# A change to a kernel

A Trainium2 kernel in raw Bass. Each change is traced through the code before it is run; then its result is given, and at the end why.

## The inputs

From the reference program:

~~~python
kernel_name = 'mk_flamingo_gated_d1_seqx_r8_be3f0d'
~~~

The reference program's inputs, by name, type and shape:

~~~text
x: float32 [128, 64, 128]
ctx_1024: float32 [128, 64, 128]
itok_BxS_8_8191: int32 [128, 64]
itok_BxS2_1_8191: int32 [128, 64]
mask_BxSxS2_if1: int32 [128, 64, 64]
g_xattn: float32 [1]
g_ffn: float32 [1]
L0_xattn_W_q: float32 [128, 128]
L0_xattn_W_k: float32 [128, 128]
L0_xattn_W_v: float32 [128, 128]
L0_xattn_W_o: float32 [128, 128]
L0_ffn_gamma: float32 [128]
L0_ffn_beta: float32 [128]
L0_ffn_w_q: float32 [2048, 128]
L0_ffn_keys: float32 [8, 32, 2, 128]
L0_ffn_key_in: float32 [1024, 128]
L0_ffn_key_out: float32 [1024, 128]
~~~

## The kernel

This version passes the check below. Parts that the changes do not touch are left out, as marked.

~~~python
import concourse.bass as bass
from concourse import mybir
from contextlib import ExitStack
import numpy as np
F32 = mybir.dt.float32
BF16 = mybir.dt.bfloat16
F16 = mybir.dt.float16
I32 = mybir.dt.int32
U16 = mybir.dt.uint16
ALU = mybir.AluOpType
ACT = mybir.ActivationFunctionType
AX = mybir.AxisListType
P = 128
B, S, D = 128, 64, 128
T = B * S // P
H, HD = 16, 8
HG = H // 4
HP = H // 2
XPIECE = 8
FH, NK, K8 = 8, 32, 8
LO = NK * NK // P
QROWS, KROWS = 9, 6
ROWS = QROWS + KROWS
G4 = 4
NG = T // G4
PAIRS = [(a, b) for a in range(K8) for b in range(K8) if (a + 1) * (b + 1) <= K8]
NC = len(PAIRS)
BLOCKS = [(0, slice(0, 1), slice(0, 8)), (8, slice(1, 2), slice(0, 4)), (12, slice(2, 4), slice(0, 2)),
          (16, slice(4, 8), slice(0, 1))]
HALF = P // 2
Q32 = P // 4
MASKED = -1.0e30
EPS = 1e-5
W_SCALE = 2.0 ** 14
W2_SCALE = 2.0 ** 11
QK_SCALE = 2.0 ** 4
SCORE = QK_SCALE ** 2
SLOPES = [float(np.float32((2.0 ** (-8.0 / H)) ** i)) for i in range(1, H + 1)]
def bf16_parts(v):
    out, rest = [], np.asarray(v, np.float32)
    for _ in range(3):
        top = (rest.view(np.uint32) & np.uint32(0xFFFF0000)).view(np.float32)
        out.append(top)
        rest = rest - top
    return out
def shape_constants():
    s = bf16_parts(-np.asarray(SLOPES, np.float32) * np.float32(SCORE))
    slope_rows = np.stack([np.repeat(s[j], S) for _ in range(3) for j in range(3)])
    of_batch = np.zeros((KROWS, P), np.float32)
    of_batch[0:3, 0:S] = 1.0
    of_batch[3:6, S:P] = 1.0
    return np.ascontiguousarray(slope_rows, np.float32), of_batch
def wait(eng, sem, value):
    if not (isinstance(value, int) and value <= 0):
        eng.wait_ge(sem, value)
def steps(eng, body, n, lead=2, tail=2):
    for i in range(lead):
        body(i, i // 2, i % 2)
    with eng.Fori(lead // 2, (n - tail) // 2) as j:
        for par in range(2):
            body(2 * j + par, j, par)
    for i in range(n - tail, n):
        body(i, i // 2, i % 2)
def group_steps(eng, body):
    for i in range(2 * G4):
        body(i, 0, i)
    with eng.Fori(1, NG // 2 - 1) as j:
        for u in range(2 * G4):
            body(2 * G4 * j + u, j, u)
    for u in range(2 * G4):
        body(T - 2 * G4 + u, NG // 2 - 1, u)
def known(i):
    return isinstance(i, int)
class Chain:
    def __init__(self, eng, sem, start=0):
        self.eng, self.sem, self.base, self.n = eng, sem, start, 0
    def at(self, base):
        self.base, self.n = base, 0
    def add(self, ins):
        self.n += 1
        ins.then_inc(self.sem, 1)
    def settle(self, but=0):
        wait(self.eng, self.sem, self.base + self.n - but)
    def link(self, ins):
        self.add(ins)
        self.settle()
def rows(ap, count):
    s = list(ap.shape)
    return ap.unsqueeze(len(s)).broadcast_to(s + [count])
def gated_block(nc, x, ctx, qpos, kpos, mask, g_x, g_f, wq, wk, wv, wo, gamma, beta, w_ffn, keys,
# ... lines 91 to 95 left out
    krows_d = nc.dram_tensor("krows_d", (B, 3, H * S), BF16, kind="Internal").ap()
    qrows_d = nc.dram_tensor("qrows_d", (B, 3, 3, S), BF16, kind="Internal").ap()
    q_d = nc.dram_tensor("q_d", (2, P, 2, G4 * P), F16, kind="Internal").ap()
    k_d = nc.dram_tensor("k_d", (2, P, 2, G4 * P), F16, kind="Internal").ap()
# ... lines 100 to 102 left out
    with es:
        def sb(name, shape, dt=F32):
            return es.enter_context(nc.sbuf_tensor(name, shape, dt))[:]
        def sem(name):
            return es.enter_context(nc.semaphore(name))
        X = sb("X", [P, T, D])
        ZT = sb("ZT", [P, T * P])
# ... lines 110 to 121 left out
        A = sb("A", [P, 2, P, HALF], F16)
        WORDS = 24576
        AR = sb("AR", [P, WORDS])
        def carver(area, total, start=0):
            at = [start]
            def carve(shape, dt=F32):
# ... lines 128 to 134 left out
                if len(shape) > 2:
                    names = "abcd"[:len(shape) - 1]
                    v = v.rearrange(f"p ({' '.join(names)}) -> p {' '.join(names)}",
                                    **{c: shape[1 + q] for q, c in enumerate(names)})
                return v
            return carve, at
        carve, _ = carver(AR, WORDS)
        WqT = carve([P, HG, 4, HD])
# ... lines 143 to 153 left out
        QHL = carve([P, 2, G4 * P], F16)
        KHL = carve([P, 2, G4 * P], F16)
# ... lines 156 to 159 left out
        E = carve([P, H, S])
        ET = carve([P, HP, P])
# ... lines 162 to 166 left out
        wnat = zcarve([P, 4, D])
        wfn = A.rearrange("p a v t -> p (a v t)").bitcast(F32)[:, 0:2 * FH * D].rearrange("p (m d) -> p m d", d=D)
        keyn = zcarve([P, 2, 2, D])
        keyT = zcarve([P, 2, 2, P])
# ... lines 171 to 178 left out
        brow_b = zcarve([KROWS, P], BF16)
        carve, at = carver(AR, WORDS)
        iota = carve([P, P, HALF], F16)
        iotaL = carve([P, LO, P], F16)
# ... lines 183 to 185 left out
        w2 = carve([P, T // 2, P], F16)
        shared = at[0]
        zb = [carve([P, 4, D]) for _ in range(2)]
        xs = [carve([P, P]) for _ in range(2)]
        sim = [carve([P, 2, FH, NK]) for _ in range(2)]
        s8 = [carve([P, 2, FH, K8]) for _ in range(2)]
        i8 = carve([P, 2, G4 * FH, K8], U16)
        i8f = carve([P, 2, G4 * FH, K8], F16)
        cand = [carve([P, FH, NC]) for _ in range(2)]
        ccode = carve([P, G4 * FH, NC], F16)
        val = carve([P, G4 * FH, K8])
        pk = carve([P, G4 * FH, K8], U16)
        planes = carve([P, NC, G4 * FH, K8], F16)
        wgt = carve([P, G4 * FH, K8])
        wnorm = carve([P, G4 * FH, K8])
        wsum = carve([P, G4 * FH])
        codeT = carve([P, 2, P], U16)
        codeHL = carve([P, 2, 2, P], U16)
        wRest = carve([P, 2, P])
        wFull = carve([P, 2, P])
        carve, at = carver(AR, WORDS, shared)
        Bm = [carve([P, 2, 2, LO, P], F16) for _ in range(2)]
        oh = carve([P, 2, LO, P], F16)
        GG = [carve([P, LO, 2, P]) for _ in range(2)]
# ... lines 210 to 212 left out
        PS = es.enter_context(nc.psum_tensor("PS", [P, 8, 512], F32))[:]
        in_w, in_p = sem("in_w"), sem("in_p")
        in_m = [sem(f"in_m{n}") for n in range(2)]
        in_x = [sem(f"in_x{n}") for n in range(T // XPIECE)]
        ids, zeros, const_rows, prep = sem("ids"), sem("zeros"), sem("const_rows"), sem("prep")
        w_T, w_T_sb, w2_ps, w2_sb, gates_ok = (sem(n) for n in ("w_T", "w_T_sb", "w2_ps", "w2_sb", "gates_ok"))
        parts_ok, parts_out, std_in, std_out = (sem(n) for n in ("parts_ok", "parts_out", "std_in", "std_out"))
        ctx_in = [sem(f"ctx_in{n}") for n in range(2)]
        rows_in = [sem(f"rows_in{n}") for n in range(2)]
        xn_ready, x_T, c_T, x_T_sb, c_T_sb = (sem(n) for n in ("xn_ready", "x_T", "c_T", "x_T_sb", "c_T_sb"))
        q_wr, k_wr, qk_in = sem("q_wr"), sem("k_wr"), sem("qk_in")
        q_ps, k_ps, v_ps, q_hi, k_hi, q_sb, k_sb, v_sb = (
            sem(n) for n in ("q_ps", "k_ps", "v_ps", "q_hi", "k_hi", "q_sb", "k_sb", "v_sb"))
        mask_ok, shifted, probs = (sem(n) for n in ("mask_ok", "shifted", "probs"))
        e_T, e_T_sb, av_ok, attn_ok = (sem(n) for n in ("e_T", "e_T_sb", "av_ok", "attn_ok"))
        attn_T, attn_T_sb, wo_ok, x2_ok, stat_ok = (
            sem(n) for n in ("attn_T", "attn_T_sb", "wo_ok", "x2_ok", "stat_ok"))
        dve0, dve1, dve2 = (sem(f"dve{n}") for n in range(3))
        z_ok, z_T, z_sb, z_stat, bn_ok = (sem(n) for n in ("z_ok", "z_T", "z_sb", "z_stat", "bn_ok"))
        xs_ok, sim_ps, sim_sb = (sem(n) for n in ("xs_ok", "sim_ps", "sim_sb"))
        idx_ok, val_ok, ccode_ok, planes_ok, diff_ok, exp_ok, rsum_ok = (
            sem(n) for n in ("idx_ok", "val_ok", "ccode_ok", "planes_ok", "diff_ok", "exp_ok", "rsum_ok"))
        picks_ok, picks_T, picks_sb, split_ok, hl_ok, w_ok, rest_ok, oh_zero = (
            sem(n) for n in ("picks_ok", "picks_T", "picks_sb", "split_ok", "hl_ok", "w_ok", "rest_ok", "oh_zero"))
        iota_ok = sem("iota_ok")
        picks_hot = sem("picks_hot")
        planes_last = sem("planes_last")
        z_act, shift_ok = sem("z_act"), sem("shift_ok")
        a_ok, p_ps, p2_sb, pt_ok, g_ok = (sem(n) for n in ("a_ok", "p_ps", "p2_sb", "pt_ok", "g_ok"))
        o_ps, gel_sb, f_ps, y_ok = (sem(n) for n in ("o_ps", "gel_sb", "f_ps", "y_ok"))
        row_tile, poolc = sem("row_tile"), sem("poolc")
        oh_ok, lo_hot = sem("oh_ok"), sem("lo_hot")
        y_out = [sem(f"y_out{n}") for n in range(2)]
        def placed(gi, part):
            two = PS[:, 2 * (gi % 2):2 * (gi % 2) + 2, :].rearrange("p b n -> p (b n)")
            return two.rearrange("p (t a c l) -> p l a c t", a=2, c=2, l=LO)[:, :, :, part, :]
        block = es.enter_context(nc.Block())
        @block.sync
        def _(sp):
            sp.dma_start(posI[:, 0, :], qpos).then_inc(in_p, 16)
            sp.dma_start(posI[:, 1, :], kpos).then_inc(in_p, 16)
            sp.dma_start(srow_f, slope_rows).then_inc(in_p, 16)
            sp.dma_start(brow_f, of_batch).then_inc(in_p, 16)
            for n, w in enumerate((wq, wk, wv, wo)):
                sp.dma_start(wnat[:, n, :], w).then_inc(in_w, 16)
            sp.dma_start(gates[:, 0:1], g_x.unsqueeze(0).broadcast_to([P, 1])).then_inc(in_w, 16)
            sp.dma_start(gates[:, 1:2], g_f.unsqueeze(0).broadcast_to([P, 1])).then_inc(in_w, 16)
            sp.dma_start(bn[:, 0:1], gamma.unsqueeze(1)).then_inc(in_w, 16)
            sp.dma_start(bn[:, 1:2], beta.unsqueeze(1)).then_inc(in_w, 16)
            sp.dma_start(wfn, w_ffn.rearrange("(m p) d -> p m d", p=P)).then_inc(in_w, 16)
            for a in range(2):
# ... lines 264 to 266 left out
            def load_ctx(n, par):
                wait(sp, c_T, n - 1)
                sp.dma_start(cb[par], ctx_t[:, bass.ds(G4 * n, G4), :]).then_inc(ctx_in[par], 16)
            def load_x(n):
                sp.dma_start(X[:, n:n + XPIECE, :], x_t[:, n:n + XPIECE, :]).then_inc(in_x[n // XPIECE], 16)
# ... lines 272 to 285 left out
            def load_rows(i, par):
                wait(sp, row_tile, 4 * i - 4)
                sp.dma_start(rrow[par][QROWS:ROWS, :], krows_t[i, :, :]).then_inc(rows_in[par], 16)
                sp.dma_start(lrow[par][0:QROWS, :].rearrange("r (c q) -> r c q", c=2), qrows_t[i, :, :, :]).then_inc(rows_in[par], 16)
            def parts_to_dram(n, par):
                wait(sp, q_sb, n + 1)
                sp.nop(nofuse=True)
                wait(sp, qk_in, 128 * n)
                sp.dma_start(q_d[par], QHL).then_inc(q_wr, 16)
                wait(sp, k_sb, n + 1)
                sp.dma_start(k_d[par], KHL).then_inc(k_wr, 16)
            def copies_back(n, par):
                wait(sp, row_tile, 16 * (n - 1))
                sp.nop(nofuse=True)
                for sem_wr, src, dst, part in ((q_wr, q_d, Qp, (0, 0, 1, 1)), (k_wr, k_d, Kp, (0, 1, 0, 1))):
                    wait(sp, sem_wr, 16 * (n + 1))
                    for c in range(4):
                        sp.dma_start(dst[par][c:P:4], src[par].rearrange("(g p) a t -> a p g t", g=HG)[part[c]]).then_inc(qk_in, 16)
# ... lines 304 to 308 left out
            def load(i, j, u):
                q, s = 2 * j + u // G4, u % G4
                if not (known(i) and i + 2 >= T):
                    load_rows(i + 2, u % 2)
                if s == 0 and not (known(q) and q + 2 >= NG):
                    load_ctx(q + 2, u // G4)
                if s == 0 and not (known(q) and q + 1 >= NG):
                    parts_to_dram(q + 1, 1 - u // G4)
                if s == 1 and not (known(q) and q + 1 >= NG):
                    copies_back(q + 1, 1 - u // G4)
            group_steps(sp, load)
            def store(p, j, par):
                wait(sp, y_ok, p + 1)
                sp.dma_start(out_t[:, bass.ds(2 * p, 2), :], yb[par]).then_inc(y_out[par], 16)
# ... lines 323 to 326 left out
        def _(pool):
            pool.memset(idf, 0.0).then_inc(ids, 1)
            pool.memset(idb, 0.0).then_inc(ids, 1)
            pool.memset(idh, 0.0).then_inc(ids, 1)
            pool.wait_ge(ids, 3)
            for m in (idf, idb, idh):
                pool.affine_select(out=m, in_=m, compare_op=ALU.not_equal, fill=1.0, base=0,
                                   pattern=[[-1, P]], channel_multiplier=1).then_inc(ids, 1)
            pool.memset(Vall, 0.0).then_inc(zeros, 1)
            pool.wait_ge(zeros, 1)
            for h2 in range(2):
                pool.memset(Vall[64 * h2:64 * h2 + 64, :, h2, HD:HD + 1], 1.0).then_inc(zeros, 1)
            pool.wait_ge(x2_ok, T)
            pool.iota(iota, pattern=[[1, P], [0, HALF]], base=0, channel_multiplier=0,
                      allow_small_or_imprecise_dtypes=True).then_inc(iota_ok, 1)
            pool.iota(iotaL, pattern=[[1, LO], [0, P]], base=0, channel_multiplier=0,
                      allow_small_or_imprecise_dtypes=True).then_inc(iota_ok, 1)
            pool.memset(planes, 0.0).then_inc(iota_ok, 1)
            pool.wait_ge(iota_ok, 3)
            def weight_rest(g):
                wait(pool, picks_sb, g + 1)
                pool.nop(nofuse=True)
                pool.tensor_tensor(wRest, wFull, w1[:, bass.ds(2 * g, 2), :], ALU.subtract).then_inc(rest_ok, 1)
            def codes_of_picks(g):
                wait(pool, picks_hot, g + 1)
                wait(pool, ccode_ok, g + 1)
                pool.nop(nofuse=True)
                for c, (a, b) in enumerate(PAIRS):
                    k0 = (a + 1) * (b + 1) - 1
                    last = pool.tensor_tensor(planes[:, c, :, k0:K8], planes[:, c, :, k0:K8],
                                              rows(ccode[:, :, c], K8 - k0), ALU.mult)
                last.then_inc(planes_ok, 1)
            def candidates(g, first=False, final=False):
                if not first:
                    weight_rest(g - 1)
                wait(pool, idx_ok, G4 * g + G4)
                pool.nop(nofuse=True)
                pool.tensor_scalar(i8f[:, 0], i8[:, 0], float(NK), 1.0, ALU.mult, ALU.mult).then_inc(poolc, 1)
                pool.tensor_copy(i8f[:, 1], i8[:, 1]).then_inc(poolc, 1)
                wait(pool, poolc, 2 * g + 2)
                wait(pool, planes_ok, g)
                for at, ra, rb in BLOCKS:
                    na, nb = ra.stop - ra.start, rb.stop - rb.start
                    last = pool.tensor_tensor(ccode[:, :, at:at + na * nb].rearrange("p t (a b) -> p t a b", a=na),
                                              rows(i8f[:, 0, :, ra], nb),
                                              i8f[:, 1, :, rb].unsqueeze(2).broadcast_to([P, G4 * FH, na, nb]), ALU.add)
                last.then_inc(ccode_ok, 1)
                wait(pool, val_ok, g + 1)
                wait(pool, picks_ok, g)
                pool.tensor_tensor(wgt, val, rows(val[:, :, 0], K8), ALU.subtract).then_inc(diff_ok, 1)
                if not final:
                    codes_of_picks(g)
                wait(pool, rsum_ok, g + 1)
                wait(pool, picks_T, g)
                pool.tensor_tensor(wnorm, wgt, rows(wsum, K8), ALU.mult).then_inc(picks_ok, 1)
            candidates(0, first=True)
            candidates(1)
            with pool.Fori(2, T // G4 - 1) as g:
                candidates(g)
            candidates(T // G4 - 1, final=True)
            weight_rest(T // G4 - 1)
            pool.wait_ge(picks_T, T // G4)
            pool.wait_ge(split_ok, T // G4)
            pool.wait_ge(hl_ok, T // G4)
            pool.wait_ge(w_ok, T // G4)
            pool.memset(oh, 0.0).then_inc(oh_zero, 1)
            def lo_hots(p, buf, q):
                wait(pool, oh_ok, p + 1)
                wait(pool, p_ps, 4 * p + 2 * q - 6)
                pool.nop(nofuse=True)
                toks = slice(HALF * q, HALF * q + HALF)
                for part, w in enumerate((w1, w2)):
                    last = pool.tensor_tensor(Bm[buf][:, :, part, :, toks], oh[:, :, :, toks],
                                              w[:, bass.ds(p, 1), toks].unsqueeze(1).broadcast_to([P, 2, LO, HALF]), ALU.mult)
                last.then_inc(lo_hot, 1)
            def weigh(p, par, gi):
                wait(pool, pt_ok, 4 * p + gi + 1)
                wait(pool, gel_sb, 4 * p + 4)
                g = GG[par][:, :, :, Q32 * gi:Q32 * gi + Q32]
                pool.tensor_tensor(g, g, Pt[gi % 2], ALU.mult).then_inc(g_ok, 1)
            lo_hots(0, 0, 0)
            lo_hots(0, 0, 1)
            def step(p, j, par):
                more = not (isinstance(p, int) and p == T // 2 - 1)
                weigh(p, par, 0)
                weigh(p, par, 1)
                if more:
                    lo_hots(p + 1, 1 - par, 0)
                weigh(p, par, 2)
                weigh(p, par, 3)
                if more:
                    lo_hots(p + 1, 1 - par, 1)
            steps(pool, step, T // 2)
        @block.scalar
        def _(act):
# ... lines 422 to 425 left out
            def x_out(n):
                wait(act, x_T, n + 1)
                wait(act, q_ps, n)
                act.activation(xT, PS[:, 1, :], ACT.Copy).then_inc(x_T_sb, 1)
            def c_out(n):
                wait(act, c_T, n + 1)
                wait(act, v_ps, 2 * n)
                src = PS[:, 2, :].rearrange("p (t k) -> p t k", k=S)
                act.activation(cT.rearrange("p t b c k -> p (t b) c k"), src.unsqueeze(2).broadcast_to([P, 2 * G4, 2, S]),
                               ACT.Copy).then_inc(c_T_sb, 1)
            def q_high(n):
                wait(act, q_ps, n + 1)
                wait(act, q_wr, 16 * n)
                act.activation(QHL[:, 0], PS[:, 1, :], ACT.Copy).then_inc(q_hi, 1)
            def k_high(n):
                wait(act, k_ps, n + 1)
                wait(act, k_wr, 16 * n)
                act.activation(KHL[:, 0], PS[:, 2, :], ACT.Copy).then_inc(k_hi, 1)
            def v_out(n, gpar, pair):
                wait(act, v_ps, 2 * n + pair + 1)
                wait(act, av_ok, 4 * n - 4)
                for h2 in range(2):
                    r = slice(64 * h2, 64 * h2 + 64)
                    src = PS[r, 1, :].rearrange("p (m a d) -> p m a d", a=2, d=HD)[:, :, h2, :]
                    m0 = (gpar * G4 + 2 * pair) * 2 * HP
                    last = act.activation(Vall[r, m0:m0 + 4 * HP, h2, 0:HD], src, ACT.Copy)
                last.then_inc(v_sb, 1)
            def attn_out(i):
                wait(act, attn_T, i + 1)
                wait(act, wo_ok, i)
                act.activation(aT, PS[:, 0, 0:P], ACT.Copy).then_inc(attn_T_sb, 1)
# ... lines 457 to 469 left out
            def step(i, j, u):
# ... lines 471 to 474 left out
                for n in range(2):
# ... lines 476 to 478 left out
                    if s == 0 and next1:
                        (k_high if n else q_high)(q + 1)
                if not (known(i) and i < 2):
                    attn_out(i - 2)
# ... lines 483 to 495 left out
            def normalise2(c, par):
                wait(act, z_T, c - 1)
                for k in range(2, 4):
                    i = 4 * c + k
                    last = act.activation(zb[par][:, k:k + 1, :], X[:, bass.ds(i, 1), :], ACT.Identity,
                                          bias=lnt[:, 0, bass.ds(i, 1)], scale=rstd[:, bass.ds(i, 1)])
                last.then_inc(z_act, 1)
            act.wait_ge(shift_ok, 1)
            normalise2(0, 0)
            def z_out(c, j, par):
                if not (isinstance(c, int) and c == T // 4 - 1):
                    normalise2(c + 1, 1 - par)
                wait(act, z_T, c + 1)
                act.activation(ZT[:, bass.ds(c * 512, 512)], PS[:, par, :], ACT.Copy).then_inc(z_sb, 1)
# ... lines 510 to 514 left out
            def picks_out(g):
                wait(act, picks_T, g + 1)
                wait(act, split_ok, g)
                wait(act, rest_ok, g)
                act.activation(codeT.rearrange("p a b -> p (a b)"), PS[:, 2, 0:256], ACT.Copy)
                weights = PS[:, 2, 256:512].rearrange("p (a b) -> p a b", a=2)
                act.activation(w1[:, bass.ds(2 * g, 2), :], weights, ACT.Copy, scale=W_SCALE)
                act.activation(wFull, weights, ACT.Copy, scale=W_SCALE).then_inc(picks_sb, 1)
            def lists_out(g):
                wait(act, split_ok, g + 1)
                act.activation(hi16[:, bass.ds(2 * g, 2), :], codeHL[:, 0], ACT.Copy)
                act.activation(lo16[:, bass.ds(2 * g, 2), :], codeHL[:, 1], ACT.Copy).then_inc(hl_ok, 1)
                wait(act, rest_ok, g + 1)
                act.activation(w2[:, bass.ds(2 * g, 2), :], wRest, ACT.Copy, scale=W2_SCALE).then_inc(w_ok, 1)
            def normed(i, par):
                wait(act, sim_ps, i - 1)
                act.activation(xs[par], ZT[:, bass.ds(i * P, P)], ACT.Identity, bias=bn[:, 6:7],
                               scale=bn[:, 5:6]).then_inc(xs_ok, 1)
            normed(0, 0)
            def exponentials(g):
                wait(act, diff_ok, g + 1)
                act.activation(wgt, wgt, ACT.Exp).then_inc(exp_ok, 1)
            def select(g, first=False, second=False, last=False):
                for k in range(G4):
                    i = G4 * g + k
                    if not (last and k == G4 - 1):
                        normed(i + 1, (k + 1) % 2)
                    wait(act, sim_ps, i + 1)
                    wait(act, idx_ok, i - 1)
                    act.activation(sim[k % 2].rearrange("p a h k -> p (a h k)"), PS[:, k % 2, :], ACT.Copy).then_inc(sim_sb, 1)
                    if not first:
                        if k == 1:
                            exponentials(g - 1)
                            if not second:
                                lists_out(g - 2)
                        if k == 3:
                            picks_out(g - 1)
# ... lines 552 to 560 left out
            def second_part(p, gi):
                n = 4 * p + gi
                wait(act, p_ps, n + 1)
                wait(act, pt_ok, n - 1)
                act.activation(p2[gi % 2], placed(gi, 1),
                               ACT.Copy, scale=1.0 / W2_SCALE).then_inc(p2_sb, 1)
            def gelu(p, par, k):
                m = 4 * p + k
                wait(act, o_ps, m + 1)
                wait(act, f_ps, p - 1)
                act.activation(GG[par][:, 2 * k:2 * k + 2].rearrange("p l h t -> p (l h t)"), PS[:, 4 + k % 2, :],
                               ACT.Gelu).then_inc(gel_sb, 1)
# ... lines 573 to 576 left out
            def step2(p, j, par):
                second_part(p, 2)
                second_part(p, 3)
                if not (isinstance(p, int) and p == T // 2 - 1):
                    for k in range(4):
                        gelu(p + 1, 1 - par, k)
                    second_part(p + 1, 0)
                    second_part(p + 1, 1)
            steps(act, step2, T // 2)
        @block.tensor
        def _(pe):
# ... lines 588 to 599 left out
            def inputs_T(n, par, loads):
                wait(pe, xn_ready, 4 * n + 4)
                wait(pe, q_sb, n)
                wait(pe, v_sb, 2 * n)
                for t in range(G4):
                    last = pe.transpose(PS[:, 1, t * P:t * P + P], xnb[:, t, :], idf)
                last.then_inc(x_T, 1)
                wait(pe, ctx_in[par], 16 * loads)
                wait(pe, k_sb, n)
                for t in range(G4):
                    last = pe.transpose(PS[:, 2, t * P:t * P + P], cb[par][:, t, :], idf)
                last.then_inc(c_T, 1)
            def project(n):
                wait(pe, x_T_sb, n + 1)
                pe.matmul(PS[:, 1, :], WqT.rearrange("p g r d -> p (g r d)"), xT, start=True, stop=True).then_inc(q_ps, 1)
                wait(pe, c_T_sb, n + 1)
                pe.matmul(PS[:, 2, :], WkT.rearrange("p g r d -> p (g r d)"), cT[:, :, :, 0, :], start=True,
                          stop=True).then_inc(k_ps, 1)
            def project_v(n, pair):
                wait(pe, c_T_sb, n + 1)
                wait(pe, q_sb, n + 1)
                wait(pe, v_sb, 2 * n + pair)
                for t in range(2):
                    for b in range(2):
                        last = pe.matmul(PS[:, 1, (2 * t + b) * P:(2 * t + b) * P + P],
                                         cT[:, 2 * pair + t, b].rearrange("p c k -> p (c k)"), WvT, start=True, stop=True)
                last.then_inc(v_ps, 1)
# ... lines 627 to 651 left out
            def probs_T(i):
                for n in range(2):
                    wait(pe, probs, 2 * i + n + 1)
                    wait(pe, e_T_sb, 2 * i + n - 1)
                    for c in range(4):
                        p = 4 * n + c
                        last = pe.transpose(PS[:, 5 + n, c * P:c * P + P],
                                            E[:, 2 * p:2 * p + 2, :].rearrange("p h k -> p (h k)"), idf)
                    last.then_inc(e_T, 1)
            def values(i, u):
                wait(pe, e_T_sb, 2 * i + 2)
                wait(pe, attn_ok, i)
                for p in range(HP):
                    for b in range(2):
                        last = pe.matmul(PS[64 * b:64 * b + 64, 7, 18 * p:18 * p + 18], ET[:, p, 64 * b:64 * b + 64],
                                         Vt[:, u // G4, u % G4, b, p], start=True, stop=True)
                last.then_inc(av_ok, 1)
            def attn_turn(i):
                wait(pe, attn_ok, i + 1)
                wait(pe, x2_ok, i)
                pe.transpose(PS[:, 0, 0:P], attn.rearrange("p h d -> p (h d)"), idf).then_inc(attn_T, 1)
            def attn_wo(i):
                wait(pe, attn_T_sb, i + 1)
                pe.matmul(PS[:, 0, P:2 * P], aT, WoT, start=True, stop=True).then_inc(wo_ok, 1)
# ... lines 676 to 718 left out
            def z_turn(c, j, par):
                wait(pe, z_ok, c + 1)
                wait(pe, z_act, c + 1)
                wait(pe, z_sb, c - 1)
                for k in range(4):
                    last = pe.transpose(PS[:, par, k * P:k * P + P], zb[par][:, k, :], idf)
                last.then_inc(z_T, 1)
# ... lines 726 to 728 left out
            def picks_turn(g):
# ... lines 730 to 732 left out
                else:
                    wait(pe, planes_ok, g + 1)
                for q in range(2):
                    cols = slice(16 * q, 16 * q + 16)
                    for c in range(NC):
                        pe.matmul(PS[:, 2, q * P:q * P + P], planes[:, c, cols, :].rearrange("p a b -> p (a b)"), idh,
                                  start=(c == 0), stop=(c == NC - 1))
                wait(pe, picks_ok, g + 1)
                for q in range(2):
                    cols = slice(16 * q, 16 * q + 16)
                    last = pe.transpose(PS[:, 2, 256 + q * P:256 + q * P + P],
                                        wnorm[:, cols, :].rearrange("p a b -> p (a b)"), idf)
                last.then_inc(picks_T, 1)
            def sims(g, first=False):
                for k in range(G4):
                    i = G4 * g + k
                    wait(pe, xs_ok, i + 1)
                    wait(pe, sim_sb, i - 1)
                    pe.matmul(PS[:, k % 2, :], xs[k % 2], W2, start=True, stop=True).then_inc(sim_ps, 1)
                    if k == 3 and not first:
                        picks_turn(g - 1)
# ... lines 754 to 759 left out
            def expert_in(p, par, k):
                m = 4 * p + k
                wait(pe, gel_sb, m - 1)
                for n in range(2):
                    last = pe.matmul(PS[:, 4 + k % 2, n * 256:n * 256 + 256], kinT[:, 2 * k + n, :],
                                     ZT[:, bass.ds(p * 256, 256)], start=True, stop=True)
                last.then_inc(o_ps, 1)
            def place(p, par, gi):
                q = gi // 2
                n = 4 * p + gi
                wait(pe, a_ok, 2 * p + q + 1)
                wait(pe, lo_hot, 2 * p + q + 1)
                wait(pe, pt_ok, n - 1)
                for t in range(Q32):
                    last = pe.matmul(PS[:, 2 * (gi % 2) + t // 16, 32 * (t % 16):32 * (t % 16) + 32],
                                     A[:, q, :, Q32 * (gi % 2) + t], Bm[par][:, :, :, :, Q32 * gi + t],
                                     start=True, stop=True)
                last.then_inc(p_ps, 1)
            def expert_out(p, par):
                wait(pe, g_ok, 4 * p + 4)
                wait(pe, y_ok, p)
                for half in range(2):
                    for l in range(LO):
                        last = pe.matmul(PS[:, 6, half * P:half * P + P], GG[par][:, l, half, :], kout[:, l, :],
                                         start=(l == 0), stop=(l == LO - 1))
                last.then_inc(f_ps, 1)
# ... lines 786 to 789 left out
            def step2(p, j, par):
                place(p, par, 2)
                place(p, par, 3)
                if not (isinstance(p, int) and p == 0):
                    expert_out(p - 1, 1 - par)
                if not (isinstance(p, int) and p == T // 2 - 1):
                    for k in range(4):
                        expert_in(p + 1, 1 - par, k)
                    place(p + 1, 1 - par, 0)
                    place(p + 1, 1 - par, 1)
# ... lines 800 to 802 left out
        def _(dve):
            ch = Chain(dve, dve0)
            def layernorm_scale(done, tiles=slice(0, T)):
# ... lines 806 to 814 left out
                ch.settle()
                dve.scalar_tensor_tensor(t1, t0, 0.25, t1, ALU.mult, ALU.add).then_inc(std_in, 1)
                dve.wait_ge(std_out, done)
                ch.link(dve.reciprocal(rstd[:, tiles], lnt[:, 2, tiles]))
# ... lines 819 to 849 left out
            def stats_of(tiles):
                for i in tiles:
                    if i % XPIECE == 0:
                        dve.wait_ge(in_x[i // XPIECE], 16)
                    dve.bn_stats(stats[:, i:i + 1, :], X[:, i:i + 1, :]).then_inc(stat_ok, 1)
                dve.wait_ge(stat_ok, tiles[-1] + 1)
# ... lines 856 to 858 left out
            def normalise(i, n, t):
                if t == 0:
                    wait(dve, x_T, n)
                dve.tensor_scalar(xnb[:, t:t + 1, :], X[:, bass.ds(i, 1), :], mean[:, bass.ds(i, 1)], rstd[:, bass.ds(i, 1)],
                                  ALU.subtract, ALU.mult).then_inc(xn_ready, 1)
            def mask_term(i, par):
                wait(dve, row_tile, 4 * i - 4)
                dve.tensor_scalar(mb[par].unsqueeze(1), maskI[:, bass.ds(i, 1), :], 0.0, MASKED, ALU.is_equal,
                                  ALU.mult).then_inc(mask_ok, 1)
            def q_low(n):
                wait(dve, q_hi, n + 1)
                wait(dve, q_wr, 16 * n)
                dve.tensor_tensor(QHL[:, 1], PS[:, 1, :], QHL[:, 0], ALU.subtract).then_inc(q_sb, 1)
            def k_low(n):
                wait(dve, k_hi, n + 1)
                wait(dve, k_wr, 16 * n)
                dve.tensor_tensor(KHL[:, 1], PS[:, 2, :], KHL[:, 0], ALU.subtract).then_inc(k_sb, 1)
            def residual(i):
                wait(dve, wo_ok, i + 1)
                xi = X[:, bass.ds(i, 1), :]
                dve.scalar_tensor_tensor(xi, PS[:, 0, P:2 * P].unsqueeze(1), gates[:, 2:3], xi, ALU.mult,
                                         ALU.add).then_inc(x2_ok, 1)
            def stat(i):
                wait(dve, x2_ok, i + 1)
                dve.bn_stats(stats[:, bass.ds(i, 1), :], X[:, bass.ds(i, 1), :]).then_inc(stat_ok, 1)
# ... lines 884 to 896 left out
            LINKS = 3
            link1 = Chain(dve, dve1)
            def step(i, j, u):
# ... lines 900 to 911 left out
                if not (isinstance(i, int) and i == T - 1):
                    mask_term(i + 1, 1 - par)
                link1.settle()
                wait(dve, e_T, 2 * i)
                for n in range(2):
                    hs = slice(8 * n, 8 * n + 8)
                    dve.tensor_tensor(E[:, hs, :], sc[:, hs, :], rows(smax[:, hs], S), ALU.subtract).then_inc(shifted, 1)
                if not (known(i) and i < 3):
                    stat(i - 3)
# ... lines 921 to 928 left out
            def attended(i):
                wait(dve, av_ok, i + 1)
                o = PS[:, 7, 0:144].rearrange("p (h e) -> p h e", e=HD + 1)
                link1.link(dve.tensor_scalar(den, o[:, :, HD], 1.0, None, ALU.add))
                link1.link(dve.reciprocal(den, den))
                wait(dve, attn_T, i)
                dve.tensor_tensor(attn, o[:, :, 0:HD], rows(den, HD), ALU.mult).then_inc(attn_ok, 1)
            group_steps(dve, step)
            link1.at(LINKS * T - 2)
            residual(T - 3)
            attended(T - 1)
# ... lines 940 to 944 left out
            layernorm_scale(3)
            dve.scalar_tensor_tensor(lnt[:, 0, :], mean, -1.0, rstd, ALU.mult, ALU.mult).then_inc(shift_ok, 1)
            def normalise2(c, par):
                wait(dve, z_T, c - 1)
                for k in range(2):
                    i = 4 * c + k
                    last = dve.tensor_scalar(zb[par][:, k:k + 1, :], X[:, bass.ds(i, 1), :], mean[:, bass.ds(i, 1)],
                                             rstd[:, bass.ds(i, 1)], ALU.subtract, ALU.mult)
                last.then_inc(z_ok, 1)
            normalise2(0, 0)
            def statistics(c):
                wait(dve, z_sb, c + 1)
                dve.bn_stats(stats[:, bass.ds(c, 1), :], ZT[:, bass.ds(c * 512, 512)]).then_inc(z_stat, 1)
            def step1b(c, j, par):
                if not (isinstance(c, int) and c == T // 4 - 1):
                    normalise2(c + 1, 1 - par)
                if not (isinstance(c, int) and c == 0):
                    statistics(c - 1)
# ... lines 963 to 965 left out
            ch.link(dve.bn_aggr(bn[:, 2:4], stats[:, 0:T // 4, :].rearrange("p a b -> p (a b)")))
            dve.tensor_scalar(bn[:, 4:5], bn[:, 3:4], EPS, None, ALU.add).then_inc(std_in, 1)
            dve.wait_ge(std_out, 4)
            ch.link(dve.reciprocal(bn[:, 4:5], bn[:, 7:8]))
            ch.link(dve.tensor_tensor(bn[:, 5:6], bn[:, 4:5], bn[:, 0:1], ALU.mult))
            ch.link(dve.tensor_tensor(bn[:, 7:8], bn[:, 5:6], bn[:, 2:3], ALU.mult))
            dve.tensor_tensor(bn[:, 6:7], bn[:, 1:2], bn[:, 7:8], ALU.subtract).then_inc(bn_ok, 1)
            dve.wait_ge(iota_ok, 3)
            link2 = Chain(dve, dve2)
            def split(g):
                wait(dve, picks_sb, g + 1)
                wait(dve, hl_ok, g)
                dve.tensor_scalar(codeHL[:, 0], codeT, 3, None, ALU.logical_shift_right)
                dve.tensor_scalar(codeHL[:, 1], codeT, LO - 1, None, ALU.bitwise_and).then_inc(split_ok, 1)
            def hi_hots(p, q):
                wait(dve, p_ps, 4 * p + 2 * q - 2)
                src = hi16[:, bass.ds(p, 1), HALF * q:HALF * q + HALF]
                for n in range(2):
                    v = slice(64 * n, 64 * n + 64)
                    last = dve.tensor_tensor(A[:, q, v, :], src.broadcast_to([P, 64, HALF]), iota[:, v, :], ALU.is_equal)
                last.then_inc(a_ok, 1)
            def pick(k):
                for h in range(FH):
                    last = dve.max_index(pk[:, k * FH + h, :], val[:, k * FH + h, :], cand[k % 2][:, h])
                link2.add(last)
            def decode(g, last_group=False):
                if last_group:
                    dve.wait_ge(ccode_ok, T // G4)
                wait(dve, picks_T, g)
                link2.settle()
                for c, (a, b) in enumerate(PAIRS):
                    k0 = (a + 1) * (b + 1) - 1
                    if last_group:
                        last = dve.scalar_tensor_tensor(planes[:, c, :, k0:K8], pk[:, :, k0:K8], float(c),
                                                        rows(ccode[:, :, c], K8 - k0), ALU.is_equal, ALU.mult)
                    else:
                        last = dve.tensor_scalar(planes[:, c, :, k0:K8], pk[:, :, k0:K8], float(c), None, ALU.is_equal)
                last.then_inc(planes_last if last_group else picks_hot, 1)
                wait(dve, exp_ok, g + 1)
                wait(dve, picks_ok, g)
                link2.add(dve.tensor_reduce(wsum, wgt, AX.X, ALU.add))
            def select(g, first=False):
                for k in range(G4):
                    i = G4 * g + k
                    par = k % 2
                    wait(dve, sim_sb, i + 1)
                    dve.nop(nofuse=True)
                    for a in range(2):
                        for h in range(FH):
                            last = dve.max(s8[par][:, a, h, :], sim[par][:, a, h, :])
                    link2.add(last)
                    if not (first and k == 0):
                        link2.settle(but=1)
                        dve.nop(nofuse=True)
                        pick((k - 1) % G4)
                        link2.settle(but=1)
                    else:
                        link2.settle()
                    for at, ra, rb in BLOCKS:
                        na, nb = ra.stop - ra.start, rb.stop - rb.start
                        last = dve.tensor_tensor(cand[par][:, :, at:at + na * nb].rearrange("p h (a b) -> p h a b", a=na),
                                                 rows(s8[par][:, 0, :, ra], nb),
                                                 s8[par][:, 1, :, rb].unsqueeze(2).broadcast_to([P, FH, na, nb]), ALU.add)
                    link2.add(last)
                    if k == 0:
                        wait(dve, ccode_ok, g)
                        dve.nop(nofuse=True)
                    for a in range(2):
                        for h in range(FH):
                            last = dve.max_index(i8[:, a, k * FH + h, :], s8[par][:, a, h, :], sim[par][:, a, h, :])
                    last.then_inc(idx_ok, 1)
                    if k == 0 and not first:
                        decode(g - 1)
                    link2.settle()
                    if k == 0:
                        wait(dve, diff_ok, g)
                    dve.nop(nofuse=True)
                    for h in range(FH):
                        last = dve.max(val[:, k * FH + h, :], cand[par][:, h])
                    link2.add(last)
                    if k == G4 - 1:
                        link2.settle()
                        dve.sem_inc(val_ok, 1)
                    if k == 0 and not first:
                        dve.reciprocal(wsum, wsum).then_inc(rsum_ok, 1)
                    if k == 3 and not first:
                        split(g - 1)
            EACH = 4 * G4 + 1
            link2.at(0)
            select(0, first=True)
            assert link2.n == EACH - 2, link2.n
            link2.at(EACH - 2)
            select(1)
            with dve.Fori(2, T // G4) as g:
                link2.at(g * EACH - 2)
                select(g)
                assert link2.n == EACH, link2.n
            link2.at(EACH * (T // G4) - 2)
            link2.settle()
            pick(G4 - 1)
            decode(T // G4 - 1, last_group=True)
            link2.settle()
            dve.reciprocal(wsum, wsum).then_inc(rsum_ok, 1)
            hi_hots(0, 0)
            split(T // G4 - 1)
            hi_hots(0, 1)
            dve.wait_ge(hl_ok, T // G4)
            dve.wait_ge(oh_zero, 1)
            def joined(p, gi):
                n = 4 * p + gi
                wait(dve, p2_sb, n + 1)
                wait(dve, g_ok, n - 1)
                dve.tensor_tensor(Pt[gi % 2], placed(gi, 0), p2[gi % 2], ALU.add).then_inc(pt_ok, 1)
            def finish(p, j, par):
                wait(dve, f_ps, p + 1)
                wait(dve, y_out[par], 16 * j)
                dve.scalar_tensor_tensor(yb[par], PS[:, 6, 0:256].rearrange("p (a d) -> p a d", a=2), gates[:, 3:4],
                                         X[:, bass.ds(2 * p, 2), :], ALU.mult, ALU.add).then_inc(y_ok, 1)
            def lo_ones(p):
                wait(dve, lo_hot, 2 * p)
                for half in range(2):
                    r = slice(64 * half, 64 * half + 64)
                    last = dve.tensor_tensor(oh[r, half], lo16[r, bass.ds(p, 1), :].broadcast_to([64, LO, P]), iotaL[r],
                                             ALU.is_equal)
                last.then_inc(oh_ok, 1)
            lo_ones(0)
            def step2(p, j, par):
# ... lines 1093 to 1100 left out
                if not (isinstance(p, int) and p == 0):
                    finish(p - 1, j if par else j - 1, 1 - par)
                if more:
                    hi_hots(p + 1, 1)
            steps(dve, step2, T // 2, lead=4)
            finish(T // 2 - 1, T // 4 - 1, 1)
_INS = ["x", "ctx_1024", "itok_BxS_8_8191", "itok_BxS2_1_8191", "mask_BxSxS2_if1", "g_xattn", "g_ffn", "L0_xattn_W_q",
        "L0_xattn_W_k", "L0_xattn_W_v", "L0_xattn_W_o", "L0_ffn_gamma", "L0_ffn_beta", "L0_ffn_w_q", "L0_ffn_keys",
        "L0_ffn_key_in", "L0_ffn_key_out"]
def kernel(**inputs):
    import concourse.bacc as bacc
    from concourse.bass_utils import run_bass_kernel_spmd
    nc = bacc.Bacc("TRN2", target_bir_lowering=False, num_devices=1)
    arrays, args = {}, []
    given = [(n, inputs[n]) for n in _INS] + list(zip(("slope_rows", "of_batch"), shape_constants()))
    for name, a in given:
        a = np.ascontiguousarray(a)
        arrays[f"in_{name}"] = a
        args.append(nc.dram_tensor(f"in_{name}", a.shape, mybir.dt.from_np(a.dtype), kind="ExternalInput").ap())
    args.append(nc.dram_tensor("out_0", (B, S, D), F32, kind="ExternalOutput").ap())
# ... lines 1121 to 1124 left out
~~~

## The check

Each version is built for the chip and then run in the instruction-level simulator with its race detector on. The run must end, and the outputs must be finite and agree with the reference within bounds. A version can fail by a data race, a semaphore race, a deadlock, NaN or inf, wrong values, a read of memory that it has not written, or a refusal by the build. The simulator fills memory that was never written with NaN and refuses most reads of bytes that still belong to an earlier tile. The race detector takes semaphore waits and drains, with what follows from them, as order. Queue order serves between TensorE's matmuls and transposes, except in the row-tile case below; on another engine it does not order a compute instruction's write after an earlier compute instruction's read, whatever the distance. It also counts as data races, when nothing orders them, two engines on one PSUM bank and 32-partition quadrant, reads included; two matmuls from different row tiles of one tiling mode into one bank and quadrant; and two Pool instructions in which different Q7 cores both read or both write the same 16 partitions, the cores being counted from each operand's start partition. A wait on an engine's compute instruction covers its earlier compute instructions. Most reads of SBUF or PSUM bytes last written under another tensor's name are refused, padding included.

## Change 1, to the kernel above

~~~diff
--- before.py
+++ after.py
@@ -234,7 +234,7 @@
             sem(n) for n in ("idx_ok", "val_ok", "ccode_ok", "planes_ok", "diff_ok", "exp_ok", "rsum_ok"))
         picks_ok, picks_T, picks_sb, split_ok, hl_ok, w_ok, rest_ok, oh_zero = (
             sem(n) for n in ("picks_ok", "picks_T", "picks_sb", "split_ok", "hl_ok", "w_ok", "rest_ok", "oh_zero"))
-        iota_ok = sem("iota_ok")
+        s8_ok, cand_ok, iota_ok = sem("s8_ok"), sem("cand_ok"), sem("iota_ok")
         picks_hot = sem("picks_hot")
         planes_last = sem("planes_last")
         z_act, shift_ok = sem("z_act"), sem("shift_ok")
@@ -347,22 +347,24 @@
                 wait(pool, picks_sb, g + 1)
                 pool.nop(nofuse=True)
                 pool.tensor_tensor(wRest, wFull, w1[:, bass.ds(2 * g, 2), :], ALU.subtract).then_inc(rest_ok, 1)
-            def codes_of_picks(g):
-                wait(pool, picks_hot, g + 1)
-                wait(pool, ccode_ok, g + 1)
+            def sums(i, par):
+                wait(pool, s8_ok, i + 1)
                 pool.nop(nofuse=True)
-                for c, (a, b) in enumerate(PAIRS):
-                    k0 = (a + 1) * (b + 1) - 1
-                    last = pool.tensor_tensor(planes[:, c, :, k0:K8], planes[:, c, :, k0:K8],
-                                              rows(ccode[:, :, c], K8 - k0), ALU.mult)
-                last.then_inc(planes_ok, 1)
-            def candidates(g, first=False, final=False):
-                if not first:
-                    weight_rest(g - 1)
+                for at, ra, rb in BLOCKS:
+                    na, nb = ra.stop - ra.start, rb.stop - rb.start
+                    last = pool.tensor_tensor(cand[par][:, :, at:at + na * nb].rearrange("p h (a b) -> p h a b", a=na),
+                                              rows(s8[par][:, 0, :, ra], nb),
+                                              s8[par][:, 1, :, rb].unsqueeze(2).broadcast_to([P, FH, na, nb]), ALU.add)
+                last.then_inc(cand_ok, 1)
+            def differences(g):
                 wait(pool, idx_ok, G4 * g + G4)
                 pool.nop(nofuse=True)
                 pool.tensor_scalar(i8f[:, 0], i8[:, 0], float(NK), 1.0, ALU.mult, ALU.mult).then_inc(poolc, 1)
                 pool.tensor_copy(i8f[:, 1], i8[:, 1]).then_inc(poolc, 1)
+                wait(pool, val_ok, g + 1)
+                wait(pool, picks_ok, g)
+                pool.tensor_tensor(wgt, val, rows(val[:, :, 0], K8), ALU.subtract).then_inc(diff_ok, 1)
+            def codes(g):
                 wait(pool, poolc, 2 * g + 2)
                 wait(pool, planes_ok, g)
                 for at, ra, rb in BLOCKS:
@@ -371,19 +373,43 @@
                                               rows(i8f[:, 0, :, ra], nb),
                                               i8f[:, 1, :, rb].unsqueeze(2).broadcast_to([P, G4 * FH, na, nb]), ALU.add)
                 last.then_inc(ccode_ok, 1)
-                wait(pool, val_ok, g + 1)
-                wait(pool, picks_ok, g)
-                pool.tensor_tensor(wgt, val, rows(val[:, :, 0], K8), ALU.subtract).then_inc(diff_ok, 1)
-                if not final:
-                    codes_of_picks(g)
+            def codes_of_picks(g, some):
+                wait(pool, picks_hot, g + 1)
+                wait(pool, ccode_ok, g + 1)
+                pool.nop(nofuse=True)
+                for c in some:
+                    a, b = PAIRS[c]
+                    k0 = (a + 1) * (b + 1) - 1
+                    last = pool.tensor_tensor(planes[:, c, :, k0:K8], planes[:, c, :, k0:K8],
+                                              rows(ccode[:, :, c], K8 - k0), ALU.mult)
+                if c == NC - 1:
+                    last.then_inc(planes_ok, 1)
+            def weights(g):
                 wait(pool, rsum_ok, g + 1)
                 wait(pool, picks_T, g)
                 pool.tensor_tensor(wnorm, wgt, rows(wsum, K8), ALU.mult).then_inc(picks_ok, 1)
-            candidates(0, first=True)
-            candidates(1)
-            with pool.Fori(2, T // G4 - 1) as g:
-                candidates(g)
-            candidates(T // G4 - 1, final=True)
+            def during(G):
+                g = G - 1
+                differences(g)
+                codes(g)
+                sums(G4 * G, 0)
+                codes_of_picks(g, range(0, CUT1))
+                sums(G4 * G + 1, 1)
+                codes_of_picks(g, range(CUT1, CUT2))
+                sums(G4 * G + 2, 0)
+                codes_of_picks(g, range(CUT2, NC))
+                weights(g)
+                sums(G4 * G + 3, 1)
+                weight_rest(g)
+            CUT1, CUT2 = NC // 4, 3 * NC // 4
+            for k in range(G4):
+                sums(k, k % 2)
+            during(1)
+            with pool.Fori(2, T // G4) as G:
+                during(G)
+            differences(T // G4 - 1)
+            codes(T // G4 - 1)
+            weights(T // G4 - 1)
             weight_rest(T // G4 - 1)
             pool.wait_ge(picks_T, T // G4)
             pool.wait_ge(split_ok, T // G4)
@@ -1013,22 +1039,15 @@
                     for a in range(2):
                         for h in range(FH):
                             last = dve.max(s8[par][:, a, h, :], sim[par][:, a, h, :])
-                    link2.add(last)
+                    last.then_inc(s8_ok, 1)
                     if not (first and k == 0):
-                        link2.settle(but=1)
+                        link2.settle()
                         dve.nop(nofuse=True)
                         pick((k - 1) % G4)
-                        link2.settle(but=1)
-                    else:
-                        link2.settle()
-                    for at, ra, rb in BLOCKS:
-                        na, nb = ra.stop - ra.start, rb.stop - rb.start
-                        last = dve.tensor_tensor(cand[par][:, :, at:at + na * nb].rearrange("p h (a b) -> p h a b", a=na),
-                                                 rows(s8[par][:, 0, :, ra], nb),
-                                                 s8[par][:, 1, :, rb].unsqueeze(2).broadcast_to([P, FH, na, nb]), ALU.add)
-                    link2.add(last)
+                    wait(dve, s8_ok, i + 1)
+                    dve.nop(nofuse=True)
                     if k == 0:
-                        wait(dve, ccode_ok, g)
+                        wait(dve, poolc, 2 * g)
                         dve.nop(nofuse=True)
                     for a in range(2):
                         for h in range(FH):
@@ -1036,7 +1055,7 @@
                     last.then_inc(idx_ok, 1)
                     if k == 0 and not first:
                         decode(g - 1)
-                    link2.settle()
+                    wait(dve, cand_ok, i + 1)
                     if k == 0:
                         wait(dve, diff_ok, g)
                     dve.nop(nofuse=True)
@@ -1047,10 +1066,11 @@
                         link2.settle()
                         dve.sem_inc(val_ok, 1)
                     if k == 0 and not first:
+                        link2.settle(but=1)
                         dve.reciprocal(wsum, wsum).then_inc(rsum_ok, 1)
                     if k == 3 and not first:
                         split(g - 1)
-            EACH = 4 * G4 + 1
+            EACH = 2 * G4 + 1
             link2.at(0)
             select(0, first=True)
             assert link2.n == EACH - 2, link2.n
~~~

### Trace

1. Hunks in order.
 - Semaphores `s8_ok` and `cand_ok` are added.
 - Pool: `candidates` is split into `sums` (new: writes `cand`, reads `s8`, increments `cand_ok`), `differences` (`i8f`, `poolc`, `wgt`, `diff_ok`), `codes` (`ccode`), `codes_of_picks(g, some)` (`planes`, in pieces), and `weights` (`wnorm`, `picks_ok`).
 - Pool schedule: `sums(0..3)`, `during(1)`, a loop of `during(2..15)`, then a tail for group 15. `weight_rest` moves to the end of each trip.
 - DVE `select`: the `cand` adds go, `max` increments `s8_ok` instead of `dve2`, the settles change, and `ccode_ok` becomes `poolc`.
 - DVE: `cand_ok` is waited on before `val`, `settle(but=1)` precedes the reciprocal, and `EACH` becomes 9.

2. Chain counts. T = 64, so there are 16 groups. Each k adds one pick and one `val` max, 8 per group, and `decode` adds one reduce: 9 = `EACH`. Group 0 lacks the pick at k=0 and the decode: 3 + 4 = 7 = `EACH - 2`. Bases: group 1 at 7, group 2 at 18 - 2 = 16 = 7 + 9, the end at 142 = 7 + 15·9. Both asserts hold and every settle value is exact.

3. Pieces. `PAIRS` has 8+4+2+2+1+1+1+1 = 20 entries. `CUT1` = 5 and `CUT2` = 15 are assigned before `during` is called. The ranges 0–4, 5–14 and 15–19 cover each c once, and only c = 19 increments `planes_ok`, so it still rises by one a group.

4. `s8`, read after write. Does `max_index` see finished values? `wait(dve, s8_ok, i + 1)` sits before it. The vector page of the Trainium skill says that the drain does not make a same-engine read safe, so this wait is needed, and it is present. Pool's `sums` has the same threshold.

5. `s8`, overwritten at step i after reads at i-2. Pool's read is closed by DVE's `wait(dve, cand_ok, i + 1)` at step i-2, before its `val` max. DVE's own `max_index` of i-2 precedes that step's `val` max, and `link2.settle()` at step i-1 waits for it. For i = 2: the settle at step 1 has value 1, `val` of step 0. Order exists. `sim` is guarded as before by ACT's `idx_ok` wait.

6. `cand` is now written by Pool. At step i, `cand[par]` was read by the `val` max of i-2 and by the pick issued in step i-1. `wait(pool, s8_ok, i + 1)` is met by the max of step i, issued after that pick, and a wait on an engine's compute instruction covers its earlier compute instructions. The readers' side: `val` waits `cand_ok` i+1, and the pick of step i's `cand`, issued one step later, comes after that wait and a full settle. Both directions are ordered.

7. First write of `cand` inside `AR`: could attention-phase accesses still be open? `sums(0)` waits for `s8_ok` ≥ 1, so Pool inherits every wait that DVE had before its first `max`, the point after which DVE itself used to write `cand`. Nothing is lost by the move.

8. `i8`. DVE formerly waited `ccode_ok` g; now `poolc` 2g. Only the two conversions read `i8`, and each increments `poolc`, so 2g means that groups 0..g-1 are converted. `i8f` overwritten by `differences(g)`: its reader `codes(g-1)` increments `ccode_ok`, on which `codes_of_picks(g-1, ...)` waits at g. For group 15, trip 15 supplies that wait for group 14. `codes` waits `poolc` 2g+2 for its inputs.

9. `ccode` and `planes`. `codes(g)` waits `planes_ok` g, so the multiplies of g-1 are over before `ccode` changes. DVE's decode writes `planes` after `picks_T`, which follows PE's wait on `planes_ok`. Each Pool piece waits `picks_hot` and `ccode_ok` again and touches its own c. The last group has no Pool multiply; DVE waits `ccode_ok` 16, given by `codes(15)`.

10. `val`, `wgt`, `wsum`. `val_ok` follows a full settle; `val` at k=0 waits `diff_ok` g. `pk`: decode reads it at k=0, and the pick at k=1 rewrites row 0 after a settle covering the k=0 `val`, issued after the decode. `differences(g)` waits `picks_ok` g, so `weights(g-1)` has finished with `wgt`. Is the reciprocal at k=0 safe without the old full settle? The chain ends pick, reduce, val; `settle(but=1)` passes the reduce. The next reduce waits `picks_ok`, which covers Pool's read of `wsum`.

11. `weight_rest(g)` at the end of trip G = g+1 waits `picks_sb` g+1. ACT issues `lists_out(g-1)` at k=1 and `picks_out(g)` at k=3 of that select, so the old `wRest` has been read when Pool overwrites it.

12. Waiting cycles, first trip. `sums(0..3)` need only DVE's max; from Pool, DVE at k needs only `cand_ok` k+1. Idx reaches 4 and `val_ok` 1. In trip 1, Pool does the differences and codes of group 0, then `sums(4)`. DVE's decode(0) gives `picks_hot` without Pool's later work, then waits `exp_ok` 1; ACT reaches it at k=1, needing `idx_ok` 4, already met.

13. The rest of a trip, G = 8. Piece one needs `picks_hot` 8 from k=0; DVE k=1 needs `sums(33)`, behind piece one. `weights(7)` needs `rsum_ok` 8, given at k=0, and `picks_T` 7 from the previous group. `sums(35)` needs DVE's max at k=3. `weight_rest(7)` needs `picks_sb` 8: PE's printed waits on `planes_ok` 8 and `picks_ok` 8 are met before `sums(35)`. DVE's split needs the same `picks_sb` and `hl_ok` 7, given at ACT k=1. No circle. Part of `picks_turn` is left out.

14. Tail. Pool runs differences, codes, weights and rest of 15; DVE picks, decodes after `ccode_ok` 16, and reduces after `exp_ok` 16. ACT's tail lines are left out; the counts supplied, `diff_ok` 16 and `rest_ok` 16, are unchanged. Later `Bm` lies over `sim`, `s8` and `cand`, but Pool waits `oh_ok` first, which DVE gives after its last read of them.

15. Legality. `sums` is an fp32 add wholly in SBUF with the same views DVE took. Every operand starts at partition 0, so cores keep to their own partitions. No space is added, only two semaphores. The name `weights` in ACT is a separate local.

16. Weighing. No access was found unordered and no wait unmet. The riskiest new access is Pool's write of `cand[par]` against DVE's late pick, closed by `wait(pool, s8_ok, i + 1)`. The forecast is a pass, with slight doubt from the unprinted lines.

Verdict before the run: it passes the check (chance of passing: 88 in 100).

### Result

The version passed the check.

## Why change 1 passed

A near version failed with a data race:

~~~text
RaceCondition: Single-core race (core 0)
READ(AR) without proper synchronization with prior op WRITE(AR) which is DVE instruction #1098, but this READ is only synchronized with DVE instructions through #1061.
Prior Instruction I-7088 : DVE TensorReduce wait:S[exp_ok]>=1 out=[dt.float32@AR_set+19968:[[24576, 128], [1, 32]]] in=[dt.float32@AR_set+19456:[[24576, 128], [8, 32], [1, 8]]] op=AluOpType.add axis=AxisListType.X  update:S[dve2]++1
Current Instruction I-7100 : DVE Reciprocal out=[dt.float32@AR_set+19968:[[24576, 128], [1, 32]]] in=[dt.float32@AR_set+19968:[[24576, 128], [1, 32]]]  update:S[rsum_ok]++1
~~~

From that version to this one:

~~~diff
--- before.py
+++ after.py
@@ -1067,4 +1067,5 @@
                         dve.sem_inc(val_ok, 1)
                     if k == 0 and not first:
+                        link2.settle(but=1)
                         dve.reciprocal(wsum, wsum).then_inc(rsum_ok, 1)
                     if k == 3 and not first:
~~~

The most fragile place is `wsum` in `select` at k == 0: `decode` ends with `link2.add(dve.tensor_reduce(wsum, wgt, AX.X, ALU.add))`, and `dve.reciprocal(wsum, wsum)` reads it on the same engine after the eight `max` instructions that write `val`. The passing kernel had `link2.settle()` between `decode` and the `val` max, which covered the reduce. The change replaces that line with `wait(dve, cand_ok, i + 1)`, which concerns Pool's sums only.

The added `link2.settle(but=1)` closes the gap. The chain's entries in this step are the pick, the reduce and the `val` max, so leaving out one still waits for the reduce.

The near version lacks only this line. Its message names the pair: the TensorReduce, DVE #1098, and the Reciprocal, both at `AR_set+19968`, with the read ordered only through #1061. Counting back 20 `decode` instructions and 16 `max_index` puts #1061 at, likely, the end of the pick, which the settle inside `decode` covers. The printed `exp_ok` >= 1 places it in the first `decode`.

The deciding rule is in the check's text: the race detector takes semaphore waits and explicit drains, with what follows from them, as order, and among compute instructions lets queue order serve only between TensorE's matmuls and transposes, except in the row-tile case. The vector page of the Trainium skill adds that the pipeline flush after each op does not make a same-engine read-after-write safe. It also says that one intervening op removed the stale reads measured on the chip. Eight `max` instructions stand between here, so the near run shows a fault by the detector's rule and does not show stale data on the chip.

The trace in hindsight. Step 10 decided it for the `wsum` pair: it asked whether the reciprocal is safe without the old full settle, and closed that with `settle(but=1)` over pick, reduce, val, the very line the near version lacks. Steps 4 to 9, the rest of step 10 and step 11 close other moved accesses. Step 16 ranked Pool's write of `cand[par]` as riskiest; the near run shows the `wsum` pair as a real failure when its line is absent. Step 13 rested partly on left-out lines of `picks_turn`, and step 14 on ACT's left-out tail; the pass settles both for the simulator. A chip run is not run.

To carry over. When a chain's full settle is replaced by a wait on another engine's semaphore, list every same-engine result the old settle also covered, such as a reduce read by a later reciprocal, and find the line that now waits for each.
